# A change to a kernel

A Trainium2 kernel in raw Bass. Each change is traced through the code before it is run; then its result is given, and at the end why.

## The inputs

From the reference program:

~~~python
kernel_name = 'mk_vit_tower_d4_tok_img256_r4_88068c'
~~~

The reference program's inputs, by name, type and shape:

~~~text
x: float32 [128, 64, 64, 1]
L0_tok_p_w: float32 [32, 3]
L0_tok_p_b: float32 [32]
L0_tok_fw: float32 [4, 2, 32, 32, 12, 12, 2]
L0_tok_w1_w: float32 [4, 32, 32]
L0_tok_w1_b: float32 [4, 32]
L0_tok_w2_w: float32 [4, 32, 32]
L0_tok_w2_b: float32 [4, 32]
L0_tok_q1_w: float32 [4, 32]
L0_tok_q1_b: float32 [4]
L0_tok_q2_w: float32 [1, 4]
L0_tok_q2_b: float32 [1]
L0_attn_q_weight: float32 [64, 64]
L0_ffn_gate_w: float32 [64, 8]
L0_ffn_gate_b: float32 [8]
L0_ffn_w1: float32 [8, 64, 256]
L0_ffn_b1: float32 [8, 256]
L0_ffn_w2: float32 [8, 256, 64]
L0_ffn_b2: float32 [8, 64]
L1_attn_wqv_w: float32 [1536, 64]
L1_attn_wqv_b: float32 [1536]
L1_attn_wk: float32 [8, 64]
L1_attn_fanin_w: float32 [64, 64]
L1_attn_fanin_b: float32 [64]
L1_ffn_router_w: float32 [8, 64]
L1_ffn_w1: float32 [8, 64, 64]
L1_ffn_b1: float32 [8, 64]
L1_ffn_w2: float32 [8, 64, 64]
L1_ffn_b2: float32 [8, 64]
L2_attn_Wqkv: float32 [192, 64]
L2_attn_ln1_g: float32 [64]
L2_attn_ln1_b: float32 [64]
L2_attn_W1: float32 [64, 64]
L2_attn_b1: float32 [64]
L2_attn_W2: float32 [64, 64]
L2_attn_b2: float32 [64]
L2_attn_ln2_g: float32 [64]
L2_attn_ln2_b: float32 [64]
L2_ffn_Wr: float32 [64, 8]
L2_ffn_br: float32 [8]
L2_ffn_W1: float32 [8, 64, 128]
L2_ffn_b1: float32 [8, 128]
L2_ffn_W2: float32 [8, 128, 64]
L2_ffn_b2: float32 [8, 64]
L2_ffn_gamma: float32 [64]
L2_ffn_beta: float32 [64]
L3_attn_w_norm1: float32 [64]
L3_attn_w_qkv: float32 [64, 192]
L3_attn_w_out: float32 [64, 64]
L3_attn_b_out: float32 [64]
L3_attn_w_norm2: float32 [64]
L3_ffn_W_gat: float32 [64, 16]
L3_ffn_att_src: float32 [4, 4]
L3_ffn_att_dst: float32 [4, 4]
L3_ffn_b_gat: float32 [16]
L3_ffn_ln_gamma: float32 [16]
L3_ffn_ln_beta: float32 [16]
L3_ffn_W1: float32 [4, 64, 128]
L3_ffn_b1: float32 [4, 128]
L3_ffn_W2: float32 [4, 128, 64]
L3_ffn_b2: float32 [4, 64]
L3_ffn_edge_index: int32 [2, 262144]
~~~

## The kernel

This version passes the check below. Parts that the changes do not touch are left out, as marked.

~~~python
import itertools
import numpy as np
from contextlib import ExitStack, contextmanager
import concourse.bass as bass
from concourse import mybir
F32 = mybir.dt.float32
I32 = mybir.dt.int32
BF16 = mybir.dt.bfloat16
F16 = mybir.dt.float16
ALU = mybir.AluOpType
ACT = mybir.ActivationFunctionType
AX = mybir.AxisListType.X
P = 128
# ... lines 14 to 31 left out
        self.ident, self.ones, self.upto, self.before, self.iota = c["ident"], c["ones"], c["upto"], c["before"], c["iota"]
# ... lines 33 to 122 left out
    sp = np.zeros((4, KQ, KYG, KX, 2, GI))
# ... lines 124 to 868 left out
def pick_first_of(c, v, t, val, key, pick, tmp, e):
# ... lines 870 to 872 left out
    c.link(v.tensor_tensor(pick, val, bc(key, e), ALU.is_equal))
    c.link(v.tensor_tensor(pick, pick, order, ALU.mult))
    c.link(v.tensor_reduce(tmp, pick, AX, ALU.max))
    c.link(v.tensor_tensor(pick, pick, bc(tmp, e), ALU.is_equal))
# ... lines 877 to 1038 left out
def experts(t, name, make_gate, E, F, act_fn, w1, b1, w2, b2, pick, base, finish, gain=None, shift=None, beside=None, late=None):
# ... lines 1040 to 1045 left out
    with ExitStack() as ctx:
# ... lines 1047 to 1064 left out
        with t.stage(*names, *gate_sems, "f_loaded", "row_placed", "row_out", "pool_first0", "pool_first1") as (block, own, centred, squared, var_ready, std_ready, x_ready, xt_turned, xt_moved, l_done, each_ready,
# ... lines 1066 to 1091 left out
            def _(pe):
# ... lines 1093 to 1121 left out
                def spreads(p):
# ... lines 1123 to 1125 left out
                    if shared == 1:
                        for j in range(2):
# ... lines 1128 to 1130 left out
                            pe.matmul(g_bank[j][:, :], pick[half, 2 * v + j, :], gate_t[half, g % 2, :], start=True, stop=True).then_inc(g_spread, 1)
                    else:
                        if p >= 2:
                            pe.wait_ge(gated, 2 * (p - 1))
                        pe.matmul(g_bank[p % 2][:, :], pick[0:4 * E, v, :], gate_t[0:4 * E, g % 2, :], start=True, stop=True).then_inc(g_spread, 1)
# ... lines 1136 to 2131 left out
                def add_log(k):
                    pe.wait_ge(ln_done, k + 1)
                    pe.matmul(sums[k % 2][:, :], t.eight[:, :], ln[:], start=False, stop=True, skip_group_check=True).then_inc(add_done, 1)
                def values(k):
                    pe.wait_ge(xt_moved, k // 4 + 1)
                    take_any((vf_moved, k + 1))
                    pe.matmul(any_b[:, :], xq[:, k // GP % 2, k % GP, :], wvf, start=True, stop=True).then_inc(vf_done, 1)
                def backs(k):
                    take_any((vb_moved, k + 1))
                    for m in range(2):
                        for e in range(2):
                            last = pe.matmul(any_b[e * D:(e + 1) * D, m * 256:(m + 1) * 256], own_xt(k, m), wvb[:, e * 256:(e + 1) * 256], start=True, stop=True)
                    last.then_inc(vb_done, 1)
                def turn(k):
                    pe.wait_ge(a_done, k + 1)
                    if k >= 1:
                        pe.wait_ge(at_moved, k)
                    for n in range(4):
                        last = pe.transpose(turn_b[:, n * P:(n + 1) * P], a[:, k % 2, 2 * n:2 * n + 2, :].rearrange("p e s -> p (e s)"), t.ident[:, :])
                    last.then_inc(turn_done, 1)
                def out(k):
                    pe.wait_ge(at_moved, k + 1)
                    pe.wait_ge(vf_moved, k + 1)
                    pe.wait_ge(vb_moved, k + 1)
                    if k >= 2:
                        pe.wait_ge(o_moved, k - 1)
                    dst = out_b[:, k % 2 * S:k % 2 * S + S]
                    for e in range(NH):
                        pe.matmul(dst, vf[:, k % 2, e].rearrange("p m w -> p (m w)"), a[:, k % 2, e, :], start=(e == 0), stop=False, skip_group_check=True)
                    for n in range(4):
                        for m in range(2):
                            last = pe.matmul(dst[m * D:(m + 1) * D, :], vb[:, k % 2, m, n, :], at[:, k % 2, n, m * S:(m + 1) * S], start=False, stop=(n == 3), skip_group_check=True)
                    last.then_inc(out_done, 1)
                def fan_in(g):
                    pe.wait_ge(y_ready, g + 1)
                    take_any((h_added, g + 1))
                    for j in range(GP):
                        for m in range(2):
                            r = slice(m * D, (m + 1) * D)
                            last = pe.matmul(any_b[r, j * D:(j + 1) * D], y[r, j, :], fan[r, :], start=True, stop=True)
                    last.then_inc(fan_done, 1)
                pe.wait_ge(wsum_ready, 1)
                turn_in(0, 0)
                queries(0)
                turn_in(0, 1)
                for k in range(TILES + 1):
                    g, r = k // GP, k % GP
                    for i in range(I16):
                        if k < TILES:
                            if i == 0:
                                offsets(k)
                            step(k, i)
                            if i == 5:
                                values(k)
                            if i == 8:
                                backs(k)
                            if i == 11 and k + 1 < TILES:
                                queries(k + 1)
                        if k >= 1:
                            if i == 1:
                                den(k - 1)
                            if i == 3:
                                add_log(k - 1)
                            if i == 6:
                                turn(k - 1)
                            if i == 10:
                                out(k - 1)
                        if g + 1 < GROUPS and 5 <= r < 7 and i == 12:
                            turn_in(g + 1, r - 5)
                        if 1 <= g < GROUPS and r == 1 and i == 9:
                            fan_in(g - 1)
                fan_in(GROUPS - 1)
NODES = NB * S
EDGES = 262144
LISTED = EDGES + NODES
COLS = LISTED // P
RUN = 64
CHUNKS_E = LISTED // (P * RUN)
ROWS = LISTED // RUN
HD, EX = 4, 4
# ... lines 2212 to 2218 stand in the diff
TB = HD * EX + 2 * HD
def clear_pool_dma(p, sem):
    p.dma_reset(range(sem.num, sem.num + 1))
    p.sem_clear(sem)
class Scatter:
    def __init__(self, t, ctx, name, pos, edges, dst):
        self.idx, self.edges, self.dst = pos, edges, dst
        self.rows = t.sb(name + "_rows", [P, COLS, 2], I32, ctx=ctx)
    def fetch(self, sp, loaded):
        sp.dma_start(self.rows[:], self.edges).then_inc(loaded, 16)
    def send_some(self, p, first, count, sent):
        for k in range(first, first + count):
            p.indirect_dma_start(out=self.dst, out_offset=bass.IndirectOffsetOnAxis(ap=self.idx[:, k:k + 1], axis=0),
                                 in_=self.rows[:, k, :], in_offset=None).then_inc(sent, 16)
COLUMN_CUTS = (0, 220, 572, 1056, 1584, COLS)
ROW_CUTS = (0, 528, 1056, 1584, COLS)
COLUMN_PARTS, ROW_PARTS = len(COLUMN_CUTS) - 1, len(ROW_CUTS) - 1
WIDEST = 528
STEP_COLS = 44
SEND_STEPS = COLS // STEP_COLS
ROW_BINS = NODES // P + 1
ACT_BINS = 52
EARLY_COUNTS = 73
COLUMN_FIRST = P + 1
ROW_FIRST = ROW_PARTS + ROW_BINS + 1
ROW_CHUNK = 54
RELOAD_CHUNKS = (12, 24, 36)
TAIL_ITEMS = 8
FIRST_LAYER_ITEMS = 16
NORM_ITEMS = 8
UNIT_ITEMS = 82
def slot_us(n):
    u, ch = divmod(n, CHUNKS)
    if ch:
        return 28 if u % LAYERS == LAYERS - 1 else 44
    if u % LAYERS == 0:
        return 131 if u else 143
    return 53 if u % LAYERS == LAYERS - 1 else 67
def spread_items(costs, offset, done, first):
    upto = [done] * (first + 1)
    for n in range(first, IGROUPS * LAYERS * CHUNKS):
        spent = 0.0
        while done < len(costs) and spent + costs[done] <= slot_us(n):
            if done == offset and spent > 18:
                break
            spent += costs[done]
            done += 1
        upto.append(done)
    return upto
def column_plan():
    costs = [2.5] * P + [6.0]
    for lo, hi in zip(COLUMN_CUTS, COLUMN_CUTS[1:]):
        costs += [0.4 + 0.0042 * (hi - lo)] * P
    return spread_items(costs, P, EARLY_COUNTS, 0)
def row_plan():
    costs = [5.0] * ROW_PARTS + [2.5] * ROW_BINS + [6.0] + [0.4 + 0.0042 * WIDEST] * (ROW_PARTS * ROW_BINS)
    return spread_items(costs, ROW_FIRST - 1, 0, ROW_CHUNK)
TOWER_ROWS = row_plan()[-1] - ROW_FIRST
TOWER_PARTS = TOWER_ROWS // ROW_BINS
TOKEN_ITEMS = ROW_PARTS * ROW_BINS - TOWER_ROWS - TAIL_ITEMS - FIRST_LAYER_ITEMS - NORM_ITEMS - UNIT_ITEMS
EARLY_PARTS = (TOWER_ROWS + TAIL_ITEMS + TOKEN_ITEMS + FIRST_LAYER_ITEMS) // ROW_BINS
class EdgeRank:
    def __init__(self, t, d, kept, side):
        sb = lambda name, shape, dt=F32, ctx=side: t.sb("r_" + name, shape, dt, ctx=ctx, side="right")
        self.t = t
        self.column_place = d["place1"].rearrange("(p c) -> p c", p=P)
        self.row_place = d["place2"].rearrange("(p c) w -> p (c w)", p=P)
        self.edges, self.dst = d["listed"], d["sorted1"]
        self.by_column = d["sorted1"].rearrange("(p c) w -> p c w", p=P)
        self.end = d["starts"][NODES:NODES + 1].rearrange("(a b) -> a b", b=1)
        self.pos = sb("pos", [P, COLS], I32, kept)
        self.key = sb("key", [P, COLS], BF16)
        self.hit = sb("hit", [P, WIDEST], BF16)
        work = sb("work", [P, 2, WIDEST])
        self.run, self.posf = work[:, 0, :], work[:, 1, :]
        self.seen = work[:].rearrange("p a c -> p (a c)").bitcast(BF16)
        self.hist = sb("hist", [P, P])
        self.base = sb("base", [P, P])
        self.ends = sb("ends", [P, 1], I32)
        self.under = sb("under", [P, ACT_BINS + 2])
# ... lines 2299 to 2408 left out
def graph_table(t, d, start, wg, att_src, att_dst, el, keep, flag, far, first, begin, tab):
    nc = t.nc
    CK = TILES // IT
    BANKS = -(-CHUNKS_E // 4)
    with ExitStack() as ctx:
# ... lines 2414 to 2417 left out
        bits = sb("bits", [P, CHUNKS_E, TURNED], I32)
        near = sb("near", [P, CHUNKS_E, TURNED])
        near_t = sb("near_t", [TURNED, CHUNKS_E * P], F16)
# ... lines 2421 to 2426 left out
        with t.stage(*names) as (block, asked, where_in, starts_kept, loaded, own, near_ready, near_turned, near_moved, near_kept, centred, squared, var_ready, std_ready,
# ... lines 2428 to 2445 left out
            def _(pe):
                def turn_near(b):
                    if b >= 2:
                        pe.wait_ge(near_moved, b - 1)
                    for c in range(4 * b, min(4 * b + 4, CHUNKS_E)):
# ... lines 2451 to 2475 left out
            def _(act):
                def move_near(b):
                    width = (min(4 * b + 4, CHUNKS_E) - 4 * b) * P
# ... lines 2479 to 2495 left out
            def _(v):
# ... lines 2497 to 2500 left out
                    c.link(v.tensor_tensor(prod[:], wg, a[0:D], ALU.mult))
                    c.link(v.tensor_reduce(tab_w[:, 16 + HD * n:16 + HD * (n + 1)], prod[:].rearrange("p (h e) -> p h e", e=EX), AX, ALU.add))
                v.wait_ge(loaded, 32)
                sources = el[:, 1:COLS + 1, 0].rearrange("p (c j) -> p c j", j=RUN)[:, :, ASKED:RUN]
                c.link(v.tensor_scalar(bits[:], sources, NEAR * P - 1, None, ALU.bitwise_and))
                v.tensor_copy(near[:], bits[:]).then_inc(near_ready, 1)
                v.wait_ge(near_ready, 1)
                def norm(i):
                    hi, xi = t.h[:, i * IT:(i + 1) * IT, :], x[:, i % 2]
                    c.link(v.tensor_reduce(mean, hi, AX, ALU.add))
                    c.link(v.tensor_scalar(mean, mean, -1.0 / D, None, ALU.mult))
                    if i >= 2:
                        v.wait_ge(xt_turned, G * (i - 1))
                    v.tensor_tensor(xi, hi, bc(mean, D), ALU.add).then_inc(centred, 1)
                    v.wait_ge(squared, i + 1)
                    c.link(v.tensor_reduce(var, t.n_tmp[:], AX, ALU.add))
                    v.tensor_scalar(var, var, 1.0 / D, 1e-5, ALU.mult, ALU.add).then_inc(var_ready, 1)
                    v.wait_ge(std_ready, i + 1)
                    c.link(v.reciprocal(mean, var))
                    v.tensor_tensor(xi, xi, bc(mean, D), ALU.mult).then_inc(x_ready, 1)
                    v.wait_ge(x_ready, i + 1)
                for i in range(CK):
                    norm(i)
                    if i == 0:
                        c.link(v.tensor_copy(nodef[:], el[:, :, 1]))
                        c.link(v.tensor_scalar(begin[:], nodef[:, 1:2], float(NODES - 1), None, ALU.min))
                        c.link(v.tensor_copy(first[:], begin[:]))
                    if i == 1:
                        c.link(v.tensor_tensor(keep[:], nodef[:, 1:COLS + 1], nodef[:, 0:COLS], ALU.is_equal))
                        c.link(v.tensor_scalar(flag[:], keep[:], -1.0, 1.0, ALU.mult, ALU.add))
                    if i == 2:
                        c.link(v.tensor_scalar(bits[:], sources, 9, None, ALU.logical_shift_right))
                        c.link(v.tensor_copy(far[:], bits[:]))
def graph_attention(t, d, start, wg, att_src, att_dst, b_gat, gamma, beta, scores):
    nc = t.nc
    NEG = -1e30
    with ExitStack() as outer:
        tail3 = t.sb("g_tail3", [P, 3, 20], ctx=outer)
        sb = lambda name, shape, dt=F32: t.sb("g_" + name, shape, dt, ctx=outer)
        el = sb("el", [P, COLS + 1, 2], I32)
        keep = sb("keep", [P, COLS])
        flag = sb("flag", [P, COLS])
        far = sb("far", [P, CHUNKS_E, TURNED])
        first = sb("first", [P, 1], I32)
        begin = sb("begin", [P, 1])
        tab = sb("tab", [P, TILES, TB])
        graph_table(t, d, start, wg, att_src, att_dst, el, keep, flag, far, first, begin, tab)
        with ExitStack() as ctx:
            GB, LR, HB, LEAD = 3, 6, 3, 2
            TURNS = CHUNKS_E * PICKS
            WIDE = PICK_COLS * P
            sb = lambda name, shape, dt=F32: t.sb("g_" + name, shape, dt, ctx=ctx)
            g = sb("g", [P, GB, RUN, TB])
            g0 = sb("g0", [P, TB])
            fence = sb("fence", [P, RUN])
            own_score = sb("own_score", [P, 2, HD, RUN])
            e = sb("e", [P, HD, RUN])
            a = sb("a", [P, HD, RUN])
            m = sb("m", [P, 2, HD, RUN + 1])
            r = sb("r", [P, HD, RUN])
            vals = sb("vals", [P, HD, EX, RUN])
            st = sb("st", [P, 2, RUN, HD, EX + 2])
            near = sb("near", [P, LR, WIDE], F16)
            hot = sb("hot", [P, HB, NEAR, WIDE], BF16)
            apart = sb("apart", [P, 2, WIDE], F16)
            parts = sb("parts", [P, NEAR, 3, HD * EX, FAR], BF16)
            left = sb("left", [P, NEAR, FAR, HD * EX])
            mask = sb("mask", [P, TURNED, FAR])
            prod = sb("prod", [P, PICK_COLS, HD * EX, FAR])
            part = sb("part", [P, TURNED, HD * EX])
            names = ["own", "em", "ee_ready", "st_ready", "even_kept", "odd_kept", "hot_near", "hot_far", "apart_done", "picked_out", "chosen", "table_split", "pool_first0", "pool_row0", "pool_row1", "pool_row2"]
            names += [f"near_in{n}" for n in range(LR)]
            with t.stage(*names) as (block, own, em, ee_ready, st_ready, even_sent, odd_sent, hot_v, hot_a, apart_done, picked, chosen, table_split, first_in, *rest):
                gathered, near_in = rest[0:GB], rest[GB:]
                state_sent = (even_sent, odd_sent)
                @block.sync
                def _(sp):
                    def near_to(lo, hi):
                        for n in range(lo, hi):
                            if n >= LR:
# ... lines 2581 to 2592 stand in the diff
                def _(p):
                    p.indirect_dma_start(out=g0[:], out_offset=None, in_=d["table"], in_offset=bass.IndirectOffsetOnAxis(ap=first[:, 0:1], axis=0)).then_inc(first_in, 16)
                    for c in range(CHUNKS_E):
                        if c >= GB:
                            p.wait_ge(st_ready, c - GB + 1)
                        for j in range(ASKED):
                            at = c * RUN + j + 1
                            p.indirect_dma_start(out=g[:, c % GB, j, :], out_offset=None, in_=d["table"], in_offset=bass.IndirectOffsetOnAxis(ap=el[:, at, 0:1], axis=0)).then_inc(gathered[c % GB], 16)
                    p.wait_ge(first_in, 16)
                    for k in range(GB):
                        p.wait_ge(gathered[k], 16 * ASKED * len(range(k, CHUNKS_E, GB)))
                @block.tensor
                def _(pe):
                    pe.wait_ge(table_split, 1)
                    for n in range(TURNS):
                        pe.wait_ge(hot_v, n + 1)
                        pe.wait_ge(hot_a, n + 1)
                        if n >= 4:
                            pe.wait_ge(chosen, n - 3)
                        for j in range(PICK_COLS):
                            out = t.bank[n % 4 * 2 + j // 2][:, j % 2 * 256:j % 2 * 256 + 256]
                            for k in range(NEAR):
                                for s in range(3):
                                    last = pe.matmul(out, hot[:, n % HB, k, j * P:(j + 1) * P], parts[:, k, s].rearrange("p f i -> p (f i)"), start=(k == 0 and s == 0), stop=(k == NEAR - 1 and s == 2))
                        last.then_inc(picked, 1)
                @block.scalar
                def _(act):
                    def hot_far(n):
                        act.wait_ge(near_in[n % LR], 16 * (n // LR + 1))
                        if n >= HB:
                            act.wait_ge(picked, n - HB + 1)
                        if n >= 1:
                            act.wait_ge(hot_a, n)
                        for k in range(2):
                            last = act.activation(apart[:, k], near[:, n % LR, :], ACT.Abs, bias=t.place[:, NEAR + 2 + k:NEAR + 3 + k])
                        last.then_inc(apart_done, 1)
                        act.wait_ge(apart_done, n + 1)
# ... lines 2630 to 2635 stand in the diff
                        if c >= 0:
# ... lines 2637 to 2644 stand in the diff
                    iota_far = t.iota[:, 0:FAR].unsqueeze(1).broadcast_to([P, TURNED, FAR])
                    def hot_near(n):
                        if n < TURNS:
                            v.wait_ge(near_in[n % LR], 16 * (n // LR + 1))
                            if n >= HB:
                                v.wait_ge(picked, n - HB + 1)
                            for k in range(2):
                                last = v.tensor_scalar(hot[:, n % HB, k, :], near[:, n % LR, :], t.place[:, k:k + 1], None, ALU.is_equal)
                            last.then_inc(hot_v, 1)
                    def mask_of(c):
                        q.link(v.tensor_tensor(mask[:], bc(far[:, c, :], FAR), iota_far, ALU.is_equal))
                    def choose(c, i):
                        n = PICKS * c + i
                        hot_near(n + LEAD)
                        v.wait_ge(picked, n + 1)
                        for b in range(2):
                            j = 2 * b
                            got = t.bank[n % 4 * 2 + b][:, :].rearrange("p (j f i) -> p j f i", j=2, f=HD * EX)
                            of = mask[:, PICK_COLS * i + j:PICK_COLS * i + j + 2, :].unsqueeze(2).broadcast_to([P, 2, HD * EX, FAR])
                            last = v.tensor_tensor(prod[:, j:j + 2], got, of, ALU.mult)
                        last.then_inc(chosen, 1)
                        v.wait_ge(chosen, n + 1)
                        at = ASKED + PICK_COLS * i
                        q.link(v.tensor_reduce(g[:, c % GB, at:at + PICK_COLS, 0:HD * EX], prod[:], AX, ALU.add))
                    def own_scores(c):
                        gp = g[:, c % GB, ASKED:RUN, :]
                        for k, w in enumerate((att_src, att_dst)):
                            q.link(v.tensor_tensor(part[:], gp[:, :, 0:HD * EX], w.unsqueeze(1).broadcast_to([P, TURNED, HD * EX]), ALU.mult))
                            q.link(v.tensor_reduce(gp[:, :, 16 + HD * k:16 + HD * (k + 1)], part[:].rearrange("p j (h e) -> p j h e", e=EX), AX, ALU.add))
                    t3 = tail3[:].rearrange("p a (h f) -> p a h f", f=EX + 1)
                    by_near = tab[:].rearrange("p (i n) f -> p n i f", n=NEAR)
                    for s in range(3):
                        for k in range(NEAR):
                            part_of = parts[:, k, s].rearrange("p f i -> p i f")
                            whole = by_near[:, k, :, 0:HD * EX] if s == 0 else left[:, k]
                            last = v.tensor_copy(part_of, whole)
                        q.link(last)
                        if s < 2:
                            for k in range(NEAR):
                                part_of = parts[:, k, s].rearrange("p f i -> p i f")
                                whole = by_near[:, k, :, 0:HD * EX] if s == 0 else left[:, k]
                                last = v.tensor_tensor(left[:, k], whole, part_of, ALU.subtract)
                            q.link(last)
                    v.sem_inc(table_split, 1)
                    for n in range(LEAD):
                        hot_near(n)
                    mask_of(0)
                    for i in range(PICKS):
                        choose(0, i)
                    own_scores(0)
                    for c in range(CHUNKS_E):
                        k, was = c % 2, 1 - c % 2
# ... lines 2697 to 2702 stand in the diff
                        v.wait_ge(gathered[c % GB], 16 * ASKED * (c // GB + 1))
                        q.link(v.tensor_tensor(a[:], gn[:, :, 20:24].rearrange("p j h -> p h j"), each(flag), ALU.mult))
                        for h in range(HD):
                            before = g0[:, 20 + h:21 + h] if c == 0 else own_score[:, was, h, RUN - 1:RUN]
                            last = v.tensor_tensor_scan(own_k[:, h, :], keep[:, now], a[:, h, :], before, ALU.mult, ALU.add)
# ... lines 2708 to 2713 stand in the diff
                        q.link(last)
                        q.link(v.tensor_copy(mk[:, :, 0:1], mk[:, :, 1:2] if c == 0 else m[:, was, :, RUN:RUN + 1]))
# ... lines 2716 to 2733 stand in the diff
                                last = v.tensor_tensor_scan(sk[:, :, h, f], r[:, h, :], new, before, ALU.mult, ALU.add)
# ... lines 2735 to 2743 stand in the diff
                    q.link(v.tensor_reduce(begin[:], flag[:], AX, ALU.max))
                    q.link(v.tensor_copy(tail3[:, 2, :], begin[:].broadcast_to([P, 20])))
        with ExitStack() as ctx:
            sb = lambda name, shape, dt=F32: t.sb("k_" + name, shape, dt, ctx=ctx)
            HALF = NODES // 2
            line = sb("line", [20, 3, P])
            mm = sb("mm", [20, P + 1])
            ww = sb("ww", [20, P])
            back = sb("back", [20, 2, P + 1])
            co = sb("co", [P, ST + 1])
            low = sb("low", [P, 3])
            x0 = sb("x0", [P, HALF], I32)
            x1 = sb("x1", [P, HALF], I32)
            pick = sb("pick", [P, NODES])
            end = sb("end", [P, TILES], I32)
            rowf = sb("rowf", [P, TILES])
            se = sb("se", [P, TILES, HD, EX + 2])
            sc_all = sb("sc", [P, TILES, ST + 1])
            mx = sb("mx", [P, TILES, HD])
            wa = sb("wa", [P, TILES, HD])
            wb = sb("wb", [P, TILES, HD])
            agg = sb("agg", [P, TILES, HD, EX])
            tmp = sb("tmp", [P, TILES, HD, EX])
            s1 = sb("s1", [P, TILES])
            s2 = sb("s2", [P, TILES])
            sc = sc_all[:, :, 0:ST].rearrange("p k (h f) -> p k h f", f=EX + 2)
            carry4 = co[:, 0:ST].rearrange("p (h f) -> p h f", f=EX + 2)
            with t.stage("f_loaded", "own", "staged", "pool_gathered", "turned", "add_done", "ex_done", "r_ready", "turn_done", "picked", "x_ready", "a_ready", "s_done", "s_moved", "diffs", "exped", "var_ready", "std_ready") as \
                    (block, loaded, own, staged, gathered, line_turned, row_diffs, row_exped, back_ready, back_turned, picked, floated, co_ready, sc_done, sc_moved, diffs, exped, var_ready, std_ready):
                @block.sync
                def _(sp):
                    for half in range(2):
                        if half:
                            sp.wait_ge(picked, 1)
                        for dst, off in ((x0, 0), (x1, 1)):
                            lo = half * HALF + off
                            sp.dma_start(dst[:], d["starts"][lo:lo + HALF].unsqueeze(0).broadcast_to([P, HALF])).then_inc(loaded, 16)
                    sp.wait_ge(loaded, 64)
                @block.gpsimd
                def _(p):
                    p.wait_ge(staged, 1)
                    for k in range(TILES):
                        p.indirect_dma_start(out=se[:, k].rearrange("p h f -> p (h f)"), out_offset=None, in_=d["states"], in_offset=bass.IndirectOffsetOnAxis(ap=end[:, k:k + 1], axis=0)).then_inc(gathered, 16)
                    p.wait_ge(gathered, 16 * TILES)
                @block.tensor
                def _(pe):
                    for k in range(3):
                        last = pe.transpose(t.bank[0][0:20, k * P:(k + 1) * P], tail3[:, k, :], t.ident[:, :])
                    last.then_inc(line_turned, 1)
                    pe.wait_ge(back_ready, 1)
                    for k in range(2):
                        last = pe.transpose(t.bank[1][:, k * 20:(k + 1) * 20], back[:, k, 0:P], t.ident[0:20, 0:20])
                    last.then_inc(back_turned, 1)
                    pe.wait_ge(co_ready, 1)
                    for b in range(4):
                        if b % 2 == 0:
                            pe.wait_ge(picked, b // 2 + 1)
                        for j in range(16):
                            k = b * 16 + j
                            last = pe.matmul(t.bank[2 + b][:, j * (ST + 1):(j + 1) * (ST + 1)], pick[:, k * P:(k + 1) * P], co[:], start=True, stop=True)
                        last.then_inc(sc_done, 1)
                @block.scalar
                def _(act):
                    act.wait_ge(row_diffs, 1)
                    act.activation(ww[:], ww[:], ACT.Exp).then_inc(row_exped, 1)
                    act.activation(line[:, 1, :], line[:, 1, :], ACT.Exp).then_inc(row_exped, 1)
                    for half in range(2):
                        act.wait_ge(loaded, 32 * (half + 1))
                        for x in (x0, x1):
                            act.activation(x[:].bitcast(F32), x[:], ACT.Copy).then_inc(floated, 1)
                    for b in range(4):
                        act.wait_ge(sc_done, b + 1)
                        act.activation(sc_all[:, 16 * b:16 * b + 16, :].rearrange("p k f -> p (k f)"), t.bank[2 + b][:, 0:16 * (ST + 1)], ACT.Copy).then_inc(sc_moved, 1)
                    act.wait_ge(diffs, 1)
                    act.activation(wa[:], wa[:], ACT.Exp).then_inc(exped, 1)
                    act.activation(wb[:], wb[:], ACT.Exp).then_inc(exped, 1)
                    act.wait_ge(var_ready, 1)
                    act.activation(s2[:], s2[:], ACT.Sqrt).then_inc(std_ready, 1)
                @block.vector
                def _(v):
# ... lines 2824 to 2852 left out
                    for half in range(2):
                        v.wait_ge(floated, 2 * (half + 1))
                        part = pick[:, half * HALF:(half + 1) * HALF]
# ... lines 2856 to 2933 left out
def tower_layout(inp):
# ... lines 2935 to 2947 left out
    for k, v in (("pick", one), ("pick_pairs", two), ("pick_four", one[0:4, 0:4])):
# ... lines 2949 to 2998 left out
def vit_tower(nc, const, fno_in, weights, edges, out):
    with ExitStack() as ctx:
# ... lines 3001 to 3006 left out
        for name, shape, dt in (("listed", [P, COLS, 2], I32), ("sorted1", [LISTED, 2], I32), ("sorted2", [LISTED + 1, 2], I32),
                                ("place1", [LISTED], I32), ("place2", [LISTED, 1], I32), ("starts", [NODES + 1], I32),
                                ("table", [NODES, TB], F32), ("states", [LISTED, ST], F32), ("carries", [ROWS + 1, ST], F32),
                                ("near", [CHUNKS_E * TURNED * P], F16)):
# ... lines 3011 to 3027 left out
        with ExitStack() as sending:
            by_row = Scatter(t, sending, "by_row", ranks.pos, ranks.by_column, d["sorted2"])
            experts(t, "e0", lambda ctx: TopOneGate(t, ctx, w["e0_gate"][:], w["e0_gate_b"][:]), 8, 256, ACT.Relu, w["e0_w1"], w["e0_b1"], w["e0_w2"], w["e0_b2"], w["pick"], None, "guard",
# ... lines 3031 to 3036 left out
            experts(t, "e2", lambda ctx: ImageGate(t, ctx, w["e2_gate"][:]), 8, 128, ACT.Gelu, w["e2_w1"], w["e2_b1"], w["e2_w2"], w["e2_b2"], w["pick"], "own", "norm", w["e2_gamma"][:], w["e2_beta"][:],
# ... lines 3038 to 3068 left out
~~~

## The check

Each version is built for the chip and then run in the instruction-level simulator with its race detector on. The run must end, and the outputs must be finite and agree with the reference within bounds. A version can fail by a data race, a semaphore race, a deadlock, NaN or inf, wrong values, a read of memory that it has not written, or a refusal by the build. The simulator fills memory that was never written with NaN and refuses most reads of bytes that still belong to an earlier tile. The race detector takes semaphore waits and drains, with what follows from them, as order. Queue order serves between TensorE's matmuls and transposes, except in the row-tile case below; on another engine it does not order a compute instruction's write after an earlier compute instruction's read, whatever the distance. It also counts as data races, when nothing orders them, two engines on one PSUM bank and 32-partition quadrant, reads included; two matmuls from different row tiles of one tiling mode into one bank and quadrant; and two Pool instructions in which different Q7 cores both read or both write the same 16 partitions, the cores being counted from each operand's start partition. A wait on an engine's compute instruction covers its earlier compute instructions. Most reads of SBUF or PSUM bytes last written under another tensor's name are refused, padding included.

## Change 1, to the kernel above

~~~diff
--- before.py
+++ after.py
@@ -2212,7 +2212,7 @@
 NEAR = 4
 FAR = TILES // NEAR
 PICK_COLS = 4
-PICKS = 7
+PICKS = 8
 TURNED = PICKS * PICK_COLS
 ASKED = RUN - TURNED
 ST = HD * (EX + 2)
@@ -2581,12 +2581,7 @@
                                 sp.wait_ge(hot_v, n - LR + 1)
                                 sp.wait_ge(hot_a, n - LR + 1)
                             sp.dma_start(near[:, n % LR, :], d["near"][n * WIDE:(n + 1) * WIDE].unsqueeze(0).broadcast_to([P, WIDE])).then_inc(near_in[n % LR], 16)
-                    ahead = lambda c: min(PICKS * (c + 1) + LR - 1, TURNS)
-                    near_to(0, ahead(-1))
-                    for c in range(CHUNKS_E):
-                        near_to(ahead(c - 1), ahead(c))
-                        sp.wait_ge(st_ready, c + 1)
-                        sp.dma_start(d["states"].rearrange("(p c j) f -> c p (j f)", p=P, j=RUN)[c], st[:, c % 2].rearrange("p j h f -> p (j h f)")).then_inc(state_sent[c % 2], 16)
+                    near_to(0, TURNS)
                     for k in range(2):
                         sp.wait_ge(state_sent[k], 16 * len(range(k, CHUNKS_E, 2)))
                 @block.gpsimd
@@ -2630,6 +2625,9 @@
                         for k in range(2):
                             last = act.activation(hot[:, n % HB, 2 + k, :], apart[:, k], ACT.Relu, scale=-1.0, bias=1.0)
                         last.then_inc(hot_a, 1)
+                    def state_out(c):
+                        act.wait_ge(st_ready, c + 1)
+                        act.dma_start(d["states"].rearrange("(p c j) f -> c p (j f)", p=P, j=RUN)[c], st[:, c % 2].rearrange("p j h f -> p (j h f)")).then_inc(state_sent[c % 2], 16)
                     for n in range(LEAD):
                         hot_far(n)
                     for c in range(-1, CHUNKS_E):
@@ -2637,8 +2635,11 @@
                             act.wait_ge(em, c + 1)
                             act.activation(r[:], r[:], ACT.Exp).then_inc(ee_ready, 1)
                             act.activation(e[:], e[:], ACT.Exp).then_inc(ee_ready, 1)
+                        if c >= 1:
+                            state_out(c - 1)
                         for n in range(PICKS * (c + 1) + LEAD, min(PICKS * (c + 2) + LEAD, TURNS)):
                             hot_far(n)
+                    state_out(CHUNKS_E - 1)
                 @block.vector
                 def _(v):
                     q = Chain(v, own)
@@ -2697,6 +2698,11 @@
                         now = slice(c * RUN, (c + 1) * RUN)
                         gn, mk, sk, own_k = g[:, c % GB], m[:, k], st[:, k], own_score[:, k]
                         each = lambda x: x[:, now].unsqueeze(1).broadcast_to([P, HD, RUN])
+                        def pick(i):
+                            if c + 1 < CHUNKS_E:
+                                choose(c + 1, i)
+                        if c + 1 < CHUNKS_E:
+                            mask_of(c + 1)
                         q.link(v.tensor_scalar(fence[:], flag[:, now], NEG, None, ALU.mult))
                         if c == 0:
                             v.wait_ge(first_in, 16)
@@ -2708,6 +2714,7 @@
                         q.link(last)
                         q.link(v.tensor_tensor(e[:], own_k, gn[:, :, 16:20].rearrange("p j h -> p h j"), ALU.add))
                         q.link(v.scalar_tensor_tensor(e[:], e[:], 0.2, e[:], ALU.mult, ALU.max))
+                        pick(0)
                         for h in range(HD):
                             before = NEG if c == 0 else m[:, was, h, RUN:RUN + 1]
                             last = v.tensor_tensor_scan(mk[:, h, 1:RUN + 1], fence[:], e[:, h, :], before, ALU.add, ALU.max)
@@ -2716,18 +2723,19 @@
                         q.link(v.tensor_tensor(r[:], mk[:, :, 0:RUN], mk[:, :, 1:RUN + 1], ALU.subtract))
                         q.link(v.tensor_tensor(r[:], r[:], each(keep), ALU.mult))
                         v.tensor_tensor(e[:], e[:], mk[:, :, 1:RUN + 1], ALU.subtract).then_inc(em, 1)
-                        if c + 1 < CHUNKS_E:
-                            mask_of(c + 1)
-                            choose(c + 1, 0)
+                        pick(1)
                         v.wait_ge(ee_ready, 2 * c + 2)
                         q.link(v.tensor_tensor(r[:], r[:], each(keep), ALU.mult))
                         for h in range(HD):
                             last = v.tensor_tensor(vals[:, h], gn[:, :, h * EX:(h + 1) * EX].rearrange("p j f -> p f j"),
                                                    e[:, h, :].unsqueeze(1).broadcast_to([P, EX, RUN]), ALU.mult)
                         q.link(last)
+                        pick(2)
                         if c >= 2:
                             v.wait_ge(state_sent[k], 16 * (c // 2))
                         for h in range(HD):
+                            if h >= 1:
+                                pick(2 + h)
                             for f in range(EX + 1):
                                 new = vals[:, h, f, :] if f < EX else e[:, h, :]
                                 before = 0.0 if c == 0 else st[:, was, RUN - 1, h, f:f + 1]
@@ -2735,9 +2743,8 @@
                         q.link(last)
                         q.link(v.tensor_copy(sk[:, :, :, EX + 1], mk[:, :, 1:RUN + 1].rearrange("p h j -> p j h")))
                         v.sem_inc(st_ready, 1)
+                        pick(6)
                         if c + 1 < CHUNKS_E:
-                            for i in range(1, PICKS):
-                                choose(c + 1, i)
                             own_scores(c + 1)
                     v.tensor_copy(t3[:, 0], sk[:, RUN - 1, :, 0:EX + 1])
                     v.tensor_copy(t3[:, 1], sk[:, RUN - 1, :, EX + 1:EX + 2].broadcast_to([P, HD, EX + 1]))
~~~

### Trace

1. The diff, hunk by hunk.
 - Hunk 1: `PICKS` 7 to 8. `TURNED` goes from 28 to 32, `ASKED` from 36 to 32, `TURNS` to 8*CHUNKS_E. It touches far, near, mask, part, the g column split and the "near" DRAM tensor.
 - Hunk 2: SP runs `near_to(0, TURNS)` and loses the st_ready wait and the states DMA.
 - Hunks 3 and 4: ACT gets `state_out(c)`, called in trip c for c-1, and once after the loop.
 - Hunk 5: `pick(i)` is defined and `mask_of(c + 1)` moves to the head of the chunk.
 - Hunks 6 to 8: `pick(0)` after the leaky step, `pick(1)` after em, `pick(2)` after vals, `pick(2 + h)` for h>=1, `pick(6)` after st_ready. The loop `for i in range(1, PICKS)` is removed.

2. Shapes. With ASKED = 64-32 = 32, the Pool gathers fill g columns 0..31, and own_scores uses `g[:, c % GB, ASKED:RUN, :]`, columns 32..63. choose writes `at = ASKED + PICK_COLS * i`: i=0 gives 32..35, i=6 gives 56..59, i=7 gives 60..63. part and mask have 32 columns and match the g slice. near_t has 32 partitions, which is legal. Growth per partition is small: mask by 4*16*4 = 256 bytes, part by 256 bytes, far by CHUNKS_E*16 bytes. No full total can be formed from the printed lines.

3. SP alone. Does near_to starve or overwrite? near(n) for n>=6 waits `hot_v >= n-5` and `hot_a >= n-5`, so slot n%6 is reused only after both readers of n-6. The removed `st_ready` wait guarded only the states DMA, which left with it. The final waits on state_sent stay on SP: slot k counts 16 per chunk of its parity, issued now by ACT. Nothing on SP stands in front of a needed near load, so this closes.

4. The states DMA on ACT. It is HWDGE, legal by the Trainium skill's DMA page (a DMA issued from ACT). Source st[:, c%2] is complete at st_ready = c+1: the scans and the tensor_copy are linked before `v.sem_inc(st_ready, 1)`. Overwrite at chunk c>=2 waits `state_sent[k] >= 16*(c//2)`: for c=2 that is 16, from state_out(0), issued in ACT trip 1 after em>=2. Vector raises em=2 in chunk 1, before its state_sent wait in chunk 2. Does ACT block vector's picks? In chunk c, picks reach n = 8c+8 and 8c+9 before ee_ready is needed. hot_far in ACT trip c-1 covers up to 8(c+1)+1 = 8c+9. This is exactly enough for pick(0) and pick(1), and ACT trip c then continues after em. pick(2) needs hot_a for n=8c+10, which ACT issues after state_out(c-1), already met by st_ready = c. This closes.

5. Hoisted mask. mask_of(c+1) writes mask after the choose calls of chunk c, whose products pass through `v.wait_ge(chosen, n + 1)`. For chunk 0 the eight choose(0, i) precede it and the same wait orders them. This closes on that wait.

6. Which picks run? Before the loop, `for i in range(PICKS): choose(0, i)` runs i=0..7, n=0..7. Inside trip c: pick(0), pick(1), pick(2), then h=1,2,3 give pick(3), pick(4), pick(5), then pick(6). The set is 0..6, seven calls. PICKS is 8, and the removed loop would have run up to PICKS-1 = 7. `choose(c + 1, 7)` is not called anywhere for any chunk after 0.

7. Consequence for data, trip c=0. Picks write g[:, 1, 32..59, 0:16] for chunk 1. Who writes g[:, 1, 60..63, 0:16]? The gathers for chunk 1 write `j in range(ASKED)`, columns 0..31. choose(0, *) writes slot 0. own_scores writes only features 16..23. No line writes those bytes under the name g_g. Then `own_scores(c + 1)` with c=0 runs `v.tensor_tensor(part[:], gp[:, :, 0:HD * EX], ...)` over all 32 columns, 32..63, of slot 1. That read covers columns 60..63, never written under that name. It either gives NaN fill or bytes of an earlier tensor, and is refused.

8. Does anything stop vector before that read? In trip 0 it waits for first_in, gathered[0] = 16*32, ee_ready >= 2, and picked up to 15. hot_near has run for n=0..16, so hot_v reaches 17. PE at n=14 needs hot_v>=15, hot_a>=15, chosen>=11. ACT trip 0 runs hot_far up to n=17. All are met, so the read in own_scores(1) is reached.

9. The counters after the gap. chosen stands at 8+7 = 15 at the end of trip 0. In trip c=1, pick(0) is choose(2, 0), n=16. Its hot_near(18) waits picked>=16: PE n=15 needs hot_v>=16 and chosen>=12, both met. `v.wait_ge(picked, 17)` is met too with hot_v=17. The product then raises chosen to 16, while the next line is `v.wait_ge(chosen, n + 1)` = 17. Only vector's own choose increments chosen, so vector would stand there for ever. That is a second certain fault, and it lies later in program order than own_scores(1).

10. Races by the gap: PE waits `chosen` by count before it reuses its banks, and the lagging count makes it wait longer; the writers of `hot` wait for `picked`, which does not lag, so no overwrite appears. For n=17, slot 2 would hold hot data of 14, which is stale values only and lies past the read in step 7.

11. Weighing. On every schedule own_scores(1) reads g slot 1 columns 60..63 before any write to them, at the end of the first trip. The chosen wait hangs one trip later and would be seen first only if the build looked for it. The forecast is a read of memory that was never written, with the hang as runner-up.

Verdict before the run: it reads memory that it has not written, or goes out of bounds (chance of passing: 2 in 100).

### Result

The version read memory that it had not written, or went out of bounds.

~~~text
RuntimeError: Attempt to read data for sbuf tensor g_g (id: 278) accessed memory that's potentially conflicting with
  - gt_bits (line 39, 
~~~

## Trying a fix

Steps 6 and 7 found this. The message's `g_g` (id 278) is `g`, read by `own_scores(1)` in columns 60 to 63 of slot 1; `gt_bits` last held those bytes. The message is cut after "line 39, ". `pick(7)` is missing and must precede `own_scores(c + 1)`.

~~~diff
--- before.py
+++ after.py
@@ -2745,4 +2745,5 @@
                         v.sem_inc(st_ready, 1)
                         pick(6)
+                        pick(7)
                         if c + 1 < CHUNKS_E:
                             own_scores(c + 1)
~~~

`pick(7)` fills columns 60 to 63 and raises `chosen` to 8c+16, which also closes the hang of step 9. It takes n = 8c+15, needing `hot_a` of 8c+16; ACT trip c supplies up to 8c+18 after `st_ready` = c. `hot_near` of 8c+17 waits for an earlier pick only. No space is added. The remaining risk is a fault hidden in the moved states DMA or in left-out lines that use `TURNED`. Chance of passing: 88 in 100.

The patched version passed the check.

The pass bears out that the missing call was the fault. It does not test the hang of step 9 alone, and the patched version was not run on a chip. The patch cures: all eight picks are issued, and nothing of the change is given up. "`gt_bits` last held those bytes" says more than the message, which calls the conflict potential and names no reading instruction, so `own_scores(1)` comes from the code. "Waits for an earlier pick only" leaves out a wait: `hot_near` of 8c+17 also waits on `near_in` for its load, which SP issues once `hot_v` and `hot_a` reach 8c+12, and earlier picks and ACT trip c bring both there.

## Why change 1 failed

The deciding rule is the check's: most reads of SBUF or PSUM bytes last written under another tensor's name are refused. Before the change, `choose(c + 1, 0)` and `for i in range(1, PICKS)` issued exactly `PICKS` picks per trip, so they followed the constant.

The second fault's rule is that a wait for a count never passes when its only incrementer stands behind it in the same queue.

By the code a chip would be harmed (not run): leftover bytes would enter the scores. The vector queue would then stop in trip 1, where `chosen` reaches 16 against a wait for 17.

The trace in hindsight. The forecast was right. Step 6 decided it, and step 7 carried the gap to the columns.

Step 10 is false in "slot 2 would hold hot data of 14": only planes 0 and 1, from the skipped `hot_near(17)`, would be stale, because `hot_far(17)` writes planes 2 and 3.

The result favours the second branch of step 7's doubt between NaN fill and an earlier tensor's bytes.

The second fault, in step 9, recounts correctly: 8 + 7 + 1 = 16 against 17. The patched version does not have it, since its eight picks bring `chosen` to 16 before n = 16 and to 17 after it. That hang was not run.

To carry over. When a loop is unrolled into scattered calls, or the constant that bounds it changes, list every index issued per trip and compare it with the columns that the next reader covers and with the counts that the waits expect.
